# A change to a kernel

A Trainium2 kernel in raw Bass. Each change is traced through the code before it is run; then its result is given, and at the end why.

## The inputs

From the reference program:

~~~python
kernel_name = 'mk_hybrid_d1_jaxref_r4_891d67'
~~~

The reference program's inputs, by name, type and shape:

~~~text
L0_attn_a_x: float32 [8, 512, 256]
L0_attn_a_w_qkv: float32 [256, 3072]
L0_attn_a_w_out: float32 [1024, 256]
L0_attn_a_b_out: float32 [256]
L0_attn_b_w_aq: float32 [256, 8, 128]
L0_attn_b_w_ak: float32 [256, 8, 128]
L0_attn_b_w_av: float32 [256, 8, 128]
L0_attn_b_w_ao: float32 [8, 128, 256]
L0_ffn_norm_w: float32 [256]
L0_ffn_gate_w: float32 [8, 256]
L0_ffn_gate_b: float32 [8]
L0_ffn_mlp1_w: float32 [8, 512, 256]
L0_ffn_mlp1_b: float32 [8, 512]
L0_ffn_mlp2_w: float32 [8, 256, 256]
L0_ffn_mlp2_b: float32 [8, 256]
~~~

## The kernel

This version passes the check below. Parts that the changes do not touch are left out, as marked.

~~~python
from contextlib import ExitStack
from math import log2
import numpy as np
import concourse.bass as bass
from concourse import mybir
F32 = mybir.dt.float32
F32R = mybir.dt.float32r
I32 = mybir.dt.int32
U32 = mybir.dt.uint32
ALU = mybir.AluOpType
ACT = mybir.ActivationFunctionType
AX = mybir.AxisListType.X
NB, N, D = 8, 512, 256
TT = N // 128
NT = NB * TT
E, HID = 8, 256
NS = 2 * NT + E - 1
NSP = 72
WIDE = 1280
OFF = [0, 128, 384, 768]
PTO = [0, 512, 1024, 896]
LIMIT, ALPHA = 7.0, 1.702
C_ID, C_IOTA, C_TRI, C_P, C_TOK, C_I8 = 0, 128, 256, 384, 385, 417
C_N = 432
class Sem:
    def __init__(self, h, step):
        self.h, self.step, self.n = h, step, 0
    def tick(self):
        self.n += self.step
        return (self, self.n)
class Queue:
    def __init__(self):
        self.items, self.waited = [], {}
    def wait(self, *tokens):
        for t in tokens:
            if t is None:
                continue
            if isinstance(t, list):
                self.wait(*t)
                continue
            s, v = t
            if self.waited.get(id(s), 0) < v:
                self.waited[id(s)] = v
                self.items.append(lambda e, s=s, v=v: e.wait_ge(s.h, v))
    def go(self, fn, *tokens, sig=None):
        self.wait(*tokens)
        if sig is None:
            self.items.append(fn)
            return None
        t = sig.tick()
        self.items.append(lambda e: fn(e).then_inc(sig.h, sig.step))
        return t
    def play(self, e):
        for f in self.items:
            f(e)
def program(nc, T):
    ctx = ExitStack()
    PE, AC, DV, PO, SP = Queue(), Queue(), Queue(), Queue(), Queue()
    sems = {}
    def S(name, step=1):
        if name not in sems:
            sems[name] = Sem(ctx.enter_context(nc.semaphore(name)), step)
        return sems[name]
    def dma(dst, src, name, *tokens):
        return SP.go(lambda e: e.dma_start(dst, src), *tokens, sig=S(name, 16))
    def dram(name, shape):
        return nc.dram_tensor(name, shape, F32).ap()
    with ctx:
        def sb(name, shape, dt=F32, c=ctx):
            return c.enter_context(nc.sbuf_tensor(name, shape, dt))
        bank = [ctx.enter_context(nc.psum_tensor(f"bank{i}", [128, 512], F32)) for i in range(8)]
# ... lines 72 to 91 left out
        WO = sb("WO", [128, 8, D])
# ... lines 93 to 117 left out
        def load_raw(ph, last_proj):
            return [[dma(raw1[:, 4 * i:4 * i + 4], T["w1"][:, 4 * i:4 * i + 4], f"d_raw{ph}{i}", last_proj)
                     for i in range(2)], dma(raw2, T["w2"].rearrange("p x k n -> p (x k n)"), f"d_raw{ph}2", last_proj)]
# ... lines 121 to 134 left out
        def attention(ph, start, t_prev):
            A = ph == 0
            HU = 2 if A else 1
            KD = 64 if A else 128
            NU = NB * 8
            c = ExitStack()
            def b(name, shape, dt=F32):
                return sb(f"{name}_{ph}", shape, dt, c)
            with c:
                tab = b("tab", [128, 16, 512]) if A else b("tab", [128, 3, 512])
                X = b("X", [128, 2, TT, D])
# ... lines 146 to 149 left out
                V = b("V", [128, 2, TT, 512])
                NP = 3 if A else 2
                P = b("P", [128, NP, WIDE])
                PT = b("PT", [128, 2, WIDE])
                OT = b("OT", [128, 8, 512])
# ... lines 155 to 172 left out
                if A:
                    xl = xn
                else:
                    xl = b("xl", [128, TT, D])
                    rp = b("rp", [128, 2, 2, 512])
                    rf = b("rf", [128, 2, 512])
                    yg = b("yg", [128, 4, 2, D])
                jobs = []
                k0 = dma(X[:, 0], T["x"][0].rearrange("(t p) d -> p t d", p=128), "d_x0") if A else None
                if A:
                    for _ in split_weights(0, [OT[:, i] for i in range(8)], [None] * 8, None):
# ... lines 184 to 187 left out
                if start:
                    for q in (PE, AC, DV, PO):
                        q.wait(start)
                t_x, t_xT, xT_used = {}, {}, [None]
                t_q, t_v, qk_used, v_used = {}, {}, {}, {}
                p_ready, p_exp, p_used = {}, {}, {}
                pt_ready, pt_used, ot_used = {}, {}, {}
                bank_free = {i: None for i in range(8)}
                t_y, t_xpre = {}, {}
                B_Q, B_S, B_T, B_O, B_M = (0, 1), (2, 3), (4, 5), 6, 7
                cnt = {"s": 0, "t": 0}
                def tick(n=1):
                    while jobs and n:
                        n -= 1
                        if next(jobs[0], jobs) is jobs:
                            jobs.pop(0)
                def need(what, key):
                    while key not in what:
                        tick()
                def load_x(bt):
                    k = bt % 2
                    free = t_y.get(bt - 2)
                    if A and bt == 0:
                        t_x[bt] = k0
                        return
                    if A:
                        t_x[bt] = dma(X[:, k], T["x"][bt].rearrange("(t p) d -> p t d", p=128), f"d_x{k}", free)
                        return
                    prev = rD[0].rearrange("(b t p) d -> b p t d", p=128, t=TT)
                    tx = dma(X[:, k], prev[bt], f"d_x{k}", free)
                    for t in range(TT):
                        g = bt * TT + t
                        yield
                        a = DV.go(lambda e, k=k, t=t, g=g: e.scalar_tensor_tensor(
                            X[:, k, t], yg[:, t, 0], w1[:, g:g + 1], X[:, k, t], ALU.mult, ALU.add), tx, t_yg[g],
                            sig=S("v_cb"))
                        yg_free[t] = DV.go(lambda e, k=k, t=t, g=g: e.scalar_tensor_tensor(
                            X[:, k, t], yg[:, t, 1], w2[:, g:g + 1], X[:, k, t], ALU.mult, ALU.add), a, sig=S("v_cb"))
                    t_x[bt] = yg_free[TT - 1]
                t_yg, yg_free = {}, [None] * TT
                def gather_y(bt):
                    for t in range(TT):
                        g = bt * TT + t
                        for j in range(2):
                            t_yg[g] = PO.go(lambda e, t=t, j=j, g=g: e.indirect_dma_start(
                                yg[:, t, j, :], None, yD[0], bass.IndirectOffsetOnAxis(ap=dI[:, j, g:g + 1], axis=0)),
                                yg_free[t], t_prev, sig=S(f"d_yg{t}", 16))
                        yield
                def norm(src, dst, ready, free):
                    ts = None
                    for t in range(TT):
                        ts = DV.go(lambda e, t=t: e.bn_stats(st[:, t], src(t)), ready, sig=S("v_st"))
                        if t % 2:
                            yield
                    for t in range(TT):
                        ta = DV.go(lambda e, t=t: e.bn_aggr(mv[:, t], st[:, t]), ts, sig=S("v_ag"))
                    tp = PO.go(lambda e: e.tensor_scalar(ve[:], mv[:, :, 1], 1e-5, None, ALU.add), ta, sig=S("p_ve"))
                    tp = PO.go(lambda e: e.tensor_tensor(rstd[:], ve[:], mhalf[:], ALU.pow), tp, sig=S("p_rs"))
                    yield
                    yield
                    for t in range(TT):
                        tn = DV.go(lambda e, t=t: e.tensor_scalar(dst[:, t], src(t), mv[:, t, 0:1], rstd[:, t:t + 1],
                                                                  ALU.subtract, ALU.mult), tp, free, sig=S("v_xn"))
                        if t % 2:
                            yield
                    return tn
                t_xn, xn_used, xl_used = {}, [None], [None]
                def pre(bt):
                    k = bt % 2
                    tn = yield from norm(lambda t: X[:, k, t], xn, t_x[bt], xn_used[0])
                    t_xpre[bt] = tn
                    if A:
                        for t in range(TT):
                            t_xpre[bt] = PO.go(lambda e, t=t: e.tensor_tensor(X[:, k, t], X[:, k, t], bout[:], ALU.add),
                                               tn, sig=S("p_xb"))
                    t_xn[bt] = tn
                def transpose4(src, kc, ready):
                    for t in range(TT):
                        tp = PE.go(lambda e, t=t: e.transpose(bank[B_M][:, t * 128:(t + 1) * 128],
                                                             src[:, t, kc * 128:(kc + 1) * 128], ident),
                                   ready, bank_free[B_M], sig=S("m_tr") if t == TT - 1 else None)
                    return tp
                def xpose(bt, kc):
                    need(t_xn, bt)
                    tp = transpose4(xn, kc, t_xn[bt])
                    if kc == 1:
                        xn_used[0] = tp
                    a = AC.go(lambda e: e.copy(xTh[:, kc], bank[B_M][:]), tp, xT_used[0], sig=S("a_xT"))
                    v = DV.go(lambda e: e.tensor_tensor(xTl[:, kc], bank[B_M][:], xTh[:, kc].bitcast(F32),
                                                        ALU.subtract), a, xT_used[0], sig=S("v_xT"))
                    bank_free[B_M] = [v]
                    t_xT[bt] = [a, v]
                def mm3(out, lh, ll, rh, rl, first, last, sig, *tok):
                    PE.go(lambda e: e.matmul(out, lh, rh, start=first, stop=False), *tok)
                    PE.go(lambda e: e.matmul(out, lh, rl, start=False, stop=False))
                    return PE.go(lambda e: e.matmul(out, ll, rh, start=False, stop=last), sig=sig if last else None)
                def proj_v(u, ts4):
                    bt, p = divmod(u, 8)
                    g = u // 4
                    vk = g % 2
                    c0 = 2048 + (p // 4) * 512
                    for t in ts4:
                        bk = bank[B_Q[t % 2]]
                        ts = slice(t * 128, (t + 1) * 128)
                        for kc in range(2):
                            tp = mm3(bk[:], xTh[:, kc, ts], xTl[:, kc, ts], Wh[:, kc, c0:c0 + 512],
                                     Wl[:, kc, c0:c0 + 512], kc == 0, kc == 1, S("m_v"), wsplit[(ph, 4 + p // 4)], t_xT[bt],
                                     bank_free[B_Q[t % 2]])
                        a = AC.go(lambda e, t=t, bk=bk: e.copy(V[:, vk, t], bk[:]), tp, v_used.get(g - 2),
                                  sig=S("a_v"))
                        bank_free[B_Q[t % 2]] = [a]
                        t_v.setdefault(g, []).append(a)
                    xT_used[0] = tp
                def proj_qk(u, j):
                    bt, p = divmod(u, 8)
                    k = u % 2
                    H, L = ((Qh, Ql), (Kh, Kl))[j]
                    bk = bank[B_Q[j]]
                    c0 = j * 1024 + p * 128
                    for kc in range(2):
                        tp = mm3(bk[:], Wh[:, kc, c0:c0 + 128], Wl[:, kc, c0:c0 + 128], xTh[:, kc], xTl[:, kc],
                                 kc == 0, kc == 1, S("m_qk"), wsplit[(ph, 2 * j + p // 4)], t_xT[bt], bank_free[B_Q[j]])
                    xT_used[0] = tp
                    used = qk_used.get(u - 2)
                    t_q.setdefault(u, [])
                    if A:
                        sc = 0.125 if j == 0 else 1.0
                        a = AC.go(lambda e: e.activation(H[:, k], bk[:], ACT.Copy, scale=sc), tp, used, sig=S("a_qk"))
                        v = DV.go(lambda e: e.scalar_tensor_tensor(
                            L[:, k], bk[:], sc, H[:, k].bitcast(F32), ALU.mult, ALU.subtract), a, used, sig=S("v_qk"))
                        bank_free[B_Q[j]] = [v]
                        t_q[u] += [a, v]
                        return
                    rj = rp[:, j]
                    DV.go(lambda e: e.tensor_tensor(rj[:, 0], bk[:], tab[:, 1], ALU.mult), tp, rope_free[j], sig=S("v_rp"))
                    DV.go(lambda e: e.tensor_tensor(rj[0:64, 1], bk[64:128, :], tab[64:128, 2], ALU.mult), sig=S("v_rp"))
                    v = DV.go(lambda e: e.tensor_tensor(rj[64:128, 1], bk[0:64, :], tab[0:64, 2], ALU.mult),
                              sig=S("v_rp"))
                    bank_free[B_Q[j]] = [v]
                    g = PO.go(lambda e: e.tensor_tensor(rf[:, j], rj[:, 0], rj[:, 1], ALU.add), v, rf_free[j],
                              sig=S("p_rf"))
                    rope_free[j] = rope_done[j] = g
                def proj(u, early=lambda: None):
                    if u % 4 == 0:
                        early()
                        proj_v(u, range(TT))
                    proj_qk(u, 0)
                    if u % 4:
                        early()
                    proj_qk(u, 1)
                rope_done = [None, None]
                def rope_split(u):
                    k = u % 2
                    for j, (H, L) in enumerate(((Qh, Ql), (Kh, Kl))):
                        used = qk_used.get(u - 2)
                        a = AC.go(lambda e, H=H, j=j: e.copy(H[:, k], rf[:, j]), rope_done[j], used, sig=S("a_qk"))
                        l = PO.go(lambda e, H=H, L=L, j=j: e.tensor_tensor(
                            L[:, k], rf[:, j], H[:, k].bitcast(F32), ALU.subtract), a, used, sig=S("p_lo"))
                        rf_free[j] = [a, l]
                        t_q[u] += [a, l]
                rope_free, rf_free = [None, None], [None, None]
                def scores(h, between=()):
                    between = list(between)
                    u, hl = divmod(h, HU)
                    k = u % 2
                    r = slice(64 * hl, 64 * hl + 64) if A else slice(0, 128)
                    pb = h % NP
                    tb = tab[:, h % 16] if A else tab[:, 0]
                    for t in reversed(range(TT)):
                        s = B_S[cnt["s"] % 2]
                        cnt["s"] += 1
                        w = (t + 1) * 128
                        ts = slice(t * 128, w)
                        tp = mm3(bank[s][:, 0:w], Qh[r, k, ts], Ql[r, k, ts], Kh[r, k, 0:w], Kl[r, k, 0:w],
                                 True, True, S("m_s"), t_q[u], bank_free[s])
                        v = DV.go(lambda e, s=s, w=w, t=t: e.tensor_tensor_reduce(
                            out=P[:, pb, OFF[t]:OFF[t] + w], in0=bank[s][:, 0:w], in1=tb[:, 512 - w:512], scale=1.0,
                            scalar=-3e38, op0=ALU.add, op1=ALU.max, accum_out=mx[:, pb, t:t + 1]),
                            tp, t_tab, p_used.get(h - NP), sig=S("v_mx"))
                        bank_free[s] = [v]
                        if between:
                            between.pop(0)()
                        tick()
                    qk_used[u] = tp
                    sc = 1.0 if A else 1.0 / 128
                    t_nm[h] = DV.go(lambda e: e.tensor_scalar(nm[:, pb], mx[:, pb], -sc, None, ALU.mult), v, sig=S("v_nm"))
                t_nm = {}
                def exps(h):
                    pb = h % NP
                    sc = 1.0 if A else 1.0 / 128
                    for t in range(TT):
                        ps = P[:, pb, OFF[t]:OFF[t] + (t + 1) * 128]
                        a = AC.go(lambda e, ps=ps, t=t: e.activation(ps, ps, ACT.Exp, bias=nm[:, pb, t:t + 1], scale=sc,
                                                                     accum_out=rs[:, pb, t:t + 1]), t_nm[h], sig=S("a_exp"))
                    p_exp[h] = a
                def scale(h):
                    pb = h % NP
                    r = DV.go(lambda e: e.reciprocal(rc[:, pb], rs[:, pb]), p_exp[h], sig=S("v_rc"))
                    for t in range(TT):
                        ps = P[:, pb, OFF[t]:OFF[t] + (t + 1) * 128]
                        v = DV.go(lambda e, ps=ps, t=t: e.tensor_scalar(ps, ps, rc[:, pb, t:t + 1], None, ALU.mult),
                                  r, sig=S("v_sc"))
                    p_ready[h] = v
                def flip(h):
                    pb = h % NP
                    pt = h % 2
                    pt_ready[h] = []
                    def part(cs):
                        s = B_T[cnt["t"] % 2]
                        cnt["t"] += 1
                        at = 0
                        for cc in cs:
                            for t in range(cc, TT):
                                lastone = cc == cs[-1] and t == TT - 1
                                tp = PE.go(lambda e, at=at, s=s, t=t, cc=cc: e.transpose(
                                    bank[s][:, at:at + 128], P[:, pb, OFF[t] + cc * 128:OFF[t] + cc * 128 + 128], ident),
                                    p_ready[h], bank_free[s], sig=S("m_t") if lastone else None)
                                at += 128
                        dst = PT[:, pt, PTO[cs[0]]:PTO[cs[0]] + at]
                        x = AC.go(lambda e: e.copy(dst, bank[s][:, 0:at]), tp, pt_used.get(h - 2), sig=S("a_pt"))
                        bank_free[s] = [x]
                        p_used[h] = tp
                        pt_ready[h].append(x)
                    return [lambda cs=cs: part(cs) for cs in ((0,), (1, 3), (2,))]
                def attend(u):
                    bt, p = divmod(u, 8)
                    g = u // 4
                    vk = g % 2
                    o = bank[B_O]
                    for cc in range(TT):
                        for hl in range(HU):
                            h = u * HU + hl
                            col = (u % 4) * 128 + hl * 64
                            w = 512 - cc * 128
                            out = o[64 * hl:64 * hl + 64, cc * 128:512] if A else o[:, cc * 128:512]
                            lastone = cc == TT - 1 and hl == HU - 1
                            tp = PE.go(lambda e, out=out, cc=cc, col=col, h=h, w=w: e.matmul(
                                out, V[:, vk, cc, col:col + KD], PT[:, h % 2, PTO[cc]:PTO[cc] + w],
                                start=cc == 0, stop=cc == TT - 1), pt_ready[h], t_v[g], bank_free[B_O],
                                sig=S("m_o") if lastone else None)
                    for hl in range(HU):
                        pt_used[u * HU + hl] = tp
                    if u % 4 == 3:
                        v_used[g] = tp
                    a = AC.go(lambda e: e.copy(OT[:, p], o[:]), tp, ot_used.get(bt - 1), sig=S("a_o"))
                    bank_free[B_O] = [a]
                    if p == 7:
                        t_ot[bt] = a
                t_ot = {}
                t_x1 = {}
                def outproj(bt, half):
                    k = bt % 2
                    for t2 in range(2):
                        t = half * 2 + t2
                        for ch in range(8):
                            tp = PE.go(lambda e, t=t, t2=t2, ch=ch: e.matmul(
                                bank[B_M][:, t2 * 256:t2 * 256 + 256], OT[:, ch, t * 128:(t + 1) * 128], WO[:, ch],
                                start=ch == 0, stop=ch == 7), t_ot[bt], t_wo, bank_free[B_M],
                                sig=S("m_y") if t2 == 1 and ch == 7 else None)
                    if half == 1:
                        ot_used[bt] = tp
                    add_x(bt, half, tp)
                def add_x(bt, half, tp):
                    k = bt % 2
                    v = DV.go(lambda e: e.tensor_tensor(X[:, k, 2 * half:2 * half + 2], bank[B_M][:].rearrange(
                        "p (t d) -> p t d", t=2), X[:, k, 2 * half:2 * half + 2], ALU.add), tp, t_xpre[bt], sig=S("v_x1"))
                    bank_free[B_M] = [v]
                    if half:
                        t_x1[bt] = v
                hold = {"hh": None, "xs": None, "xl": None, "hT": None, "lg": None}
                t_hh = {}
                def gate_norm(bt):
                    k = bt % 2
                    tn = yield from norm(lambda t: X[:, k, t], xl, t_x1[bt], (xn_used if A else xl_used)[0])
                    for t in range(TT):
                        ta = AC.go(lambda e, t=t: e.activation(xs[:, t], xl[:, t], ACT.Square,
                                                               accum_out=ss[:, t:t + 1]), tn, hold["xs"], sig=S("a_ss"))
                    tg = PO.go(lambda e: e.tensor_scalar(ve[:], ss[:], 1.0 / D, float(np.finfo(np.float32).eps),
                                                         ALU.mult, ALU.add), ta, sig=S("p_v2"))
                    tg = PO.go(lambda e: e.tensor_tensor(r2[:], ve[:], mhalf[:], ALU.pow), tg, sig=S("p_r2"))
                    yield
                    yield
                    yield
                    for t in range(TT):
                        th = DV.go(lambda e, t=t: e.scalar_tensor_tensor(hh[:, t], xl[:, t], r2[:, t:t + 1], nw[:],
                                                                         ALU.mult, ALU.mult), tg, hold["hh"], sig=S("v_h"))
                        if t % 2:
                            yield
                    tx = PO.go(lambda e: e.tensor_tensor(xs[:], X[:, k], xl[:], ALU.add), ta, tn, sig=S("p_xs"))
                    (xn_used if A else xl_used)[0] = [th, tx]
                    t_y[bt] = [tx]
                    dh = dma(hD[ph].rearrange("(b t p) d -> b p t d", p=128, t=TT)[bt], hh[:], "d_h", th)
# ... lines 480 to 483 left out
                t_hT = {}
                def gate_flip(bt, kc):
                    need(t_hh, bt)
                    tp = transpose4(hh, kc, t_hh[bt])
                    a = AC.go(lambda e: e.copy(hT[:, kc], bank[B_M][:]), tp, hold["hT"], sig=S("a_hT"))
                    bank_free[B_M] = [a]
                    t_hT[bt] = a
                    if kc == 1:
                        hold["hh"] = hold["hh"] + [tp]
                def gate_top(bt):
                    for t in range(TT):
                        for kc in range(2):
                            tp = PE.go(lambda e, t=t, kc=kc: e.matmul(
                                bank[B_M][:, t * E:(t + 1) * E], hT[:, kc, t * 128:(t + 1) * 128], gw[:, kc],
                                start=kc == 0, stop=kc == 1), t_hT[bt], bank_free[B_M],
                                sig=S("m_lg") if t == TT - 1 and kc == 1 else None)
                    hold["hT"] = tp
                    v = DV.go(lambda e: e.tensor_tensor(lg[:], bank[B_M][:, 0:TT * E].rearrange("p (t k) -> p t k", k=E),
                                                        gb[:].rearrange("p (a k) -> p a k", a=1).broadcast_to(
                                                            [128, TT, E]), ALU.add), tp, hold["lg"], sig=S("v_lg"))
                    bank_free[B_M] = [v]
                    jobs.append(top(bt, v))
                def top(bt, v):
                    yield
                    for t in range(TT):
                        v1 = DV.go(lambda e, t=t: e.max(v8[:, t], lg[:, t]), v, sig=S("v_m8"))
                    yield
                    for t in range(TT):
                        v2 = DV.go(lambda e, t=t: e.max_index(i8[:, t], v8[:, t], lg[:, t]), v1, sig=S("v_i8"))
                    yield
                    v2 = DV.go(lambda e: e.tensor_copy(if8[:], i8[:]), v2, sig=S("v_if"))
                    v3 = DV.go(lambda e: e.tensor_tensor(dv[:], v8[:, :, 1], v8[:, :, 0], ALU.subtract), v1, sig=S("v_dv"))
                    g0 = bt * TT
                    io = cst[:, C_I8:C_I8 + E].rearrange("p (a k) -> p a k", a=1).broadcast_to([128, TT, E])
                    for j, M in enumerate((M1, M2)):
                        m = DV.go(lambda e, j=j, M=M: e.tensor_tensor(
                            M[:, g0:g0 + TT], io, if8[:, :, j:j + 1].broadcast_to([128, TT, E]), ALU.is_equal),
                            v2, sig=S("v_M"))
                    a = AC.go(lambda e: e.activation(dv[:], dv[:], ACT.Exp), v3, sig=S("a_ev"))
                    yield
                    yield
                    v4 = DV.go(lambda e: e.tensor_scalar(w1[:, g0:g0 + TT], dv[:], 1.0, None, ALU.add), a, sig=S("v_w"))
                    v5 = DV.go(lambda e: e.reciprocal(w1[:, g0:g0 + TT], w1[:, g0:g0 + TT]), v4, sig=S("v_w"))
                    v6 = DV.go(lambda e: e.tensor_tensor(w2[:, g0:g0 + TT], w1[:, g0:g0 + TT], dv[:], ALU.mult), v5,
                               sig=S("v_w"))
                    hold["lg"] = v6
                    t_M[bt] = m
                t_M = {}
                if not A:
                    jobs.append(gather_y(0))
                jobs.append(load_x(0))
                jobs.append(pre(0))
                xpose(0, 0)
                xpose(0, 1)
                proj(0)
                if not A:
                    rope_split(0)
                for h in range(HU):
                    scores(h)
                    exps(h)
                proj(1)
                if not A:
                    rope_split(1)
                for h in range(HU):
                    scale(h)
                PF = 2 if A else 3
                for u in range(NU):
                    bt, p = divmod(u, 8)
                    nx = bt + 1 < NB
                    if A and p == 2 and nx:
                        jobs.append(load_x(bt + 1))
                    if not A and p == 0:
                        if bt >= 1:
                            outproj(bt - 1, 0)
                    for hl in range(HU):
                        h = u * HU + hl
                        n = h + HU
                        if n < NU * HU:
                            scores(n, flip(h))
                        else:
                            for f in flip(h):
                                f()
                        if not A and u >= 1 and u + 2 < NU:
                            rope_split(u + 2)
                        if n < NU * HU:
                            exps(n)
                        if A and HU <= n - 1 < NU * HU:
                            scale(n - 1)
                        if A and u + 2 < NU:
                            if u % 4 == 2:
                                proj_v(u + 2, (2 * hl, 2 * hl + 1))
                            proj_qk(u + 2, hl)
                        if A and p == 0 and bt >= 1:
                            outproj(bt - 1, hl)
                    if not A and p == 0 and bt >= 1:
                        outproj(bt - 1, 1)
                    if p == 0 and bt >= 1:
                        jobs.append(gate_norm(bt - 1))
                    if not A and p == 0 and nx:
                        if bt == 0:
                            jobs.append(gather_y(1))
                        jobs.append(load_x(bt + 1))
                        jobs.append(pre(bt + 1))
                    if bt >= 1 and p == PF:
                        gate_flip(bt - 1, 0)
                    if u == 0 and not A:
                        proj(2)
                        rope_split(2)
                    early = (lambda: scale(n)) if not A and n < NU * HU else (lambda: None)
                    if A:
                        pass
                    elif u + 3 < NU:
                        proj(u + 3, early)
                    else:
                        early()
                    if bt >= 1:
                        if p == PF:
                            gate_flip(bt - 1, 1)
                        elif p == PF + 1:
                            gate_top(bt - 1)
                    if A and p == 3 and nx:
                        jobs.append(pre(bt + 1))
                    if p == (5 if A else 4) and nx:
                        xpose(bt + 1, 0)
                    if u == (NU - 3 if A else NU - 4):
                        t_raw[ph] = load_raw(ph, xT_used[0])
                    tick()
                    attend(u)
                    tick()
                    if p == (5 if A else 4) and nx:
                        xpose(bt + 1, 1)
                    if not A and p == 5 and bt + 2 < NB:
                        jobs.append(gather_y(bt + 2))
                bt = NB - 1
                outproj(bt, 0)
                outproj(bt, 1)
                jobs.append(gate_norm(bt))
                gate_flip(bt, 0)
                gate_flip(bt, 1)
                gate_top(bt)
                need(t_M, bt)
                t_M = t_M[bt]
            ends = [S(n) for n in sems if n[0] in "mavpd"]
            return [(s, s.n) for s in ends if s.n], t_M
        def experts(ph, t_end, t_M, last):
            c = ExitStack()
            def b(name, shape, dt=F32):
                return sb(f"{name}f_{ph}", shape, dt, c)
            with c:
                W1h = b("W1h", [128, E, 2, 512], F32R)
                W1l = b("W1l", [128, E, 2, 512], F32R)
                W2 = b("W2", [128, E, 2, D])
                BR = b("BR", [2, E * 768], F32R)
# ... lines 637 to 653 left out
                G = b("G", [128, 4, D])
# ... lines 655 to 660 left out
                AT = b("AT", [128, 2, 2, 128])
                Y = b("Y", [128, 2, D])
                for q in (PE, AC, DV, PO, SP):
                    q.wait(t_end)
                v = DV.go(lambda e: e.tensor_tensor(Ms[:], M1[:], M2[:], ALU.add), t_M, sig=S("r_v"))
# ... lines 666 to 672 left out
                for k in range(E):
                    vs = DV.go(lambda e, k=k: e.tensor_tensor_scan(inc[:, :, k], one[:], Tt[:, :, k], 0.0,
                                                                  ALU.mult, ALU.add), v, von, sig=S("r_v"))
                v1 = DV.go(lambda e: e.tensor_scalar(n8[:, 0], inc[:, NT - 1], 127.0, None, ALU.add), vs, sig=S("r_v"))
                v1 = DV.go(lambda e: e.tensor_copy(ni[:], n8[:, 0]), v1, sig=S("r_v"))
                v1 = DV.go(lambda e: e.tensor_single_scalar(ni[:], ni[:], 7, ALU.arith_shift_right), v1, sig=S("r_v"))
                v1 = DV.go(lambda e: e.tensor_copy(n8[:, 1], ni[:]), v1, sig=S("r_v"))
                v1 = DV.go(lambda e: e.tensor_tensor_scan(n8[:, 2], one[:, 0:E], n8[:, 1], 0.0, ALU.mult, ALU.add), v1,
                           sig=S("r_v"))
                t_inc = v1
                v1 = DV.go(lambda e: e.tensor_tensor(n8[:, 3], n8[:, 2], n8[:, 1], ALU.subtract), v1, sig=S("r_v"))
                v1 = DV.go(lambda e: e.tensor_scalar(n8[:, 3], n8[:, 3], 128.0, None, ALU.mult), v1, sig=S("r_v"))
                v2 = DV.go(lambda e: e.tensor_tensor(tmp[:], inc[:], Tt[:], ALU.subtract), vs, sig=S("r_v"))
                v2 = DV.go(lambda e: e.tensor_tensor(tmp[:].rearrange("p t k -> p (t k)"), bank[0][:, 0:256],
                                                     tmp[:].rearrange("p t k -> p (t k)"), ALU.add), v2, sig=S("r_v"))
                v2 = DV.go(lambda e: e.tensor_tensor(tmp[:], tmp[:], n8[:, 3:4].broadcast_to([128, NT, E]), ALU.add),
                           v2, v1, sig=S("r_v"))
                for j, M in enumerate((M1, M2)):
                    v3 = DV.go(lambda e, M=M: e.tensor_tensor(tm2[:], M[:], tmp[:], ALU.mult), v2, sig=S("r_v"))
                    v2 = DV.go(lambda e, j=j: e.reduce_sum(dF[:, j], tm2[:], AX), v3, sig=S("r_v"))
                v2 = DV.go(lambda e: e.tensor_copy(dI[:], dF[:]), v2, sig=S("r_v"))
                t_dI = v2
                v2 = DV.go(lambda e: e.tensor_single_scalar(ia[:], dI[:], 7, ALU.arith_shift_right), v2, sig=S("r_v"))
                v2 = DV.go(lambda e: e.tensor_copy(fa[:], ia[:]), v2, sig=S("r_v"))
                v2 = DV.go(lambda e: e.scalar_tensor_tensor(fb[:], fa[:], -128.0, dF[:], ALU.mult, ALU.add), v2, sig=S("r_v"))
                v4 = DV.go(lambda e: e.tensor_tensor(
                    se[:], cst[0:1, C_IOTA:C_IOTA + NSP].rearrange("p (s a) -> p s a", a=1).broadcast_to([1, NSP, E]),
# ... lines 700 to 736 left out
                def gather(a):
                    t_g[a] = PO.go(lambda e: e.indirect_dma_start(G[:, a % 4], None, hD[ph], bass.IndirectOffsetOnAxis(
                        ap=idx[:, a:a + 1], axis=0)), t_idx, g_free.get(a - 4), sig=S(f"d_g{a % 4}", 16))
# ... lines 740 to 757 left out
                    def f(e):
                        r = e.value_load(etab[0:1, a:a + 1], min_val=0, max_val=E - 1)
                        ex = bass.ds(r, 1)
                        bias = BR[:, 0:E * 512].rearrange("q (x n) -> q x n", x=E)
                        e.matmul(bk[:], on2[:], bias[:, ex].rearrange("q x n -> q (x n)"), start=True, stop=False)
                        for kc in range(2):
                            wh = W1h[:, ex, kc].rearrange("p x n -> p (x n)")
                            wl = W1l[:, ex, kc].rearrange("p x n -> p (x n)")
                            e.matmul(bk[:], XTh[:, k, kc], wh, start=False, stop=False)
                            e.matmul(bk[:], XTh[:, k, kc], wl, start=False, stop=False)
                            i = e.matmul(bk[:], XTl[:, k, kc], wh, start=False, stop=kc == 1)
                        return i
# ... lines 770 to 785 left out
                def flip_a(a):
                    k = a % 2
                    bk = bank[BA[k]]
                    for kc in range(2):
                        tp = PE.go(lambda e, kc=kc: e.transpose(bk[:, kc * 128:(kc + 1) * 128],
                                                               ac[:, k, kc * 128:(kc + 1) * 128], ident),
                                   t_ac[a], bf[BA[k]], sig=S("f_a") if kc else None)
                    at_free[a] = tp
                    src = bk[:, 0:256].rearrange("p (a b) -> p a b", a=2)
                    x = AC.go(lambda e: e.copy(AT[:, k], src), tp, t_dn.get(a - 2), sig=S("a_at"))
                    bf[BA[k]] = [x]
                    t_at[a] = x
                t_dn = {}
                def down(a):
# ... lines 800 to 802 left out
                    def f(e):
                        r = e.value_load(etab[0:1, a:a + 1], min_val=0, max_val=E - 1)
                        ex = bass.ds(r, 1)
                        bias = BR[:, E * 512:E * 768].rearrange("q (x n) -> q x n", x=E)
                        e.matmul(bk[:, 0:D], on2[:], bias[:, ex].rearrange("q x n -> q (x n)"), start=True, stop=False)
                        for kc in range(2):
                            i = e.matmul(bk[:, 0:D], AT[:, k, kc], W2[:, ex, kc].rearrange("p x n -> p (x n)"),
                                         start=False, stop=kc == 1)
                        return i
                    tp = PE.go(f, sig=S("f_dn"))
                    t_dn[a] = tp
                    x = AC.go(lambda e: e.copy(Y[:, k], bk[:, 0:D]), tp, y_free.get(a - 2), sig=S("a_y"))
                    bf[BY[k]] = [x]
                    y_free[a] = dma(y_out[a], Y[:, k], f"d_y{k}", x)
# ... lines 817 to 823 left out
                for a in range(NS):
                    flip_a(a)
                    if a % 4 == 3:
                        next(more, None)
                    if a == 52 and not last:
                        wo_free[0] = dma(WO[:], T["wo"][1], "d_wo1")
                    if a + 3 < NS:
# ... lines 831 to 837 left out
                if last:
# ... lines 839 to 843 left out
                    for g in range(NT):
# ... lines 845 to 850 left out
                        x = DV.go(lambda e, s=s, g=g: e.scalar_tensor_tensor(
                            xr[:, s], yg[:, s, 0], w1[:, g:g + 1], xr[:, s], ALU.mult, ALU.add), tx, ty, sig=S("v_fin"))
                        x = DV.go(lambda e, s=s, g=g: e.scalar_tensor_tensor(
                            xr[:, s], yg[:, s, 1], w2[:, g:g + 1], xr[:, s], ALU.mult, ALU.add), x, sig=S("v_fin"))
                        o_free[s] = AC.go(lambda e, s=s, g=g: e.dma_start(outv[g], xr[:, s]), x, sig=S(f"d_out{s}", 16))
                    SP.wait(o_free)
                    AC.wait(o_free)
            ends = [(s, s.n) for n, s in sems.items() if s.n]
            return ends, t_yd
# ... lines 860 to 865 left out
        def _(e):
            SP.play(e)
        @block.scalar
        def _(e):
            AC.play(e)
        @block.vector
        def _(e):
            DV.play(e)
        @block.gpsimd
        def _(e):
            PO.play(e)
        @block.tensor
        def _(e):
            PE.play(e)
def constants():
    f = np.float32
    cst = np.zeros((128, C_N), f)
    p = np.arange(128)
    cst[:, C_ID:C_ID + 128] = np.eye(128)
    cst[:, C_IOTA:C_IOTA + 128] = p[None, :]
    cst[:, C_TRI:C_TRI + 128] = p[:, None] < p[None, :]
    cst[:, C_P] = p
    cst[:, C_TOK:C_TOK + NT] = np.arange(NT)[None, :] * 128 + p[:, None]
    cst[:, C_I8:C_I8 + 8] = np.arange(8)[None, :]
    start = 2 ** (-2 ** (-(log2(16) - 3)))
    slopes = np.array([start * start ** i for i in range(16)], f)
    c = np.arange(512)
    rel = -np.abs((c[None, :] - 384) - p[:, None]).astype(f)
    seen = (c[None, :] - 384) <= p[:, None]
    alibi = np.where(seen[None], rel[None] * slopes[:, None, None], f(-1e30)).astype(f)
    half = 64
    dims = np.arange(half, dtype=f)
    freq = np.power(f(10000.0), -dims / f(half)).astype(f)
    rad = np.arange(N, dtype=f)[:, None] * freq[None, :]
    cos, sin = np.cos(rad).astype(f).T, np.sin(rad).astype(f).T
    rope = np.zeros((128, 3, 512), f)
    rope[:, 0] = np.where(seen, f(0), f(-1e32))
    rope[:, 1] = np.concatenate([cos, cos])
    rope[:, 2] = np.concatenate([sin, -sin])
    return {"c_cst": cst, "c_alibi": np.ascontiguousarray(alibi.transpose(1, 0, 2)), "c_rope": rope}
def kernel(**inputs):
    import numpy as _np
    import concourse.bacc as _bacc
    from concourse import mybir as _mybir
    from concourse.bass_utils import run_bass_kernel_spmd as _run
    g = {k[3:]: _np.asarray(v) for k, v in inputs.items()}
    def rows(w):
        k = w.shape[0] // 128
        return _np.ascontiguousarray(w.reshape(k, 128, -1).transpose(1, 0, 2))
    arrays = dict(constants())
    arrays["x"] = g["attn_a_x"]
# ... lines 917 to 932 left out
    for name, a in arrays.items():
        a = _np.ascontiguousarray(a)
        feed[f"in_{name}"] = a
        t[name] = nc.dram_tensor(f"in_{name}", a.shape, _mybir.dt.from_np(a.dtype), kind="ExternalInput").ap()
    t["out"] = nc.dram_tensor("out_0", (NB, N, D), F32, kind="ExternalOutput").ap()
# ... lines 938 to 944 left out
~~~

## The check

Each version is built for the chip and then run in the instruction-level simulator with its race detector on. The run must end, and the outputs must be finite and agree with the reference within bounds. A version can fail by a data race, a semaphore race, a deadlock, NaN or inf, wrong values, a read of memory that it has not written, or a refusal by the build. The simulator fills memory that was never written with NaN and refuses most reads of bytes that still belong to an earlier tile. The race detector takes semaphore waits and drains, with what follows from them, as order. Queue order serves between TensorE's matmuls and transposes, except in the row-tile case below; on another engine it does not order a compute instruction's write after an earlier compute instruction's read, whatever the distance. It also counts as data races, when nothing orders them, two engines on one PSUM bank and 32-partition quadrant, reads included; two matmuls from different row tiles of one tiling mode into one bank and quadrant; and two Pool instructions in which different Q7 cores both read or both write the same 16 partitions, the cores being counted from each operand's start partition. A wait on an engine's compute instruction covers its earlier compute instructions. Most reads of SBUF or PSUM bytes last written under another tensor's name are refused, padding included.

## Change 1, to the kernel above

~~~diff
--- before.py
+++ after.py
@@ -232,7 +232,9 @@
                             t_yg[g] = PO.go(lambda e, t=t, j=j, g=g: e.indirect_dma_start(
                                 yg[:, t, j, :], None, yD[0], bass.IndirectOffsetOnAxis(ap=dI[:, j, g:g + 1], axis=0)),
                                 yg_free[t], t_prev, sig=S(f"d_yg{t}", 16))
-                        yield
+                            yield
+                            if bt:
+                                yield
                 def norm(src, dst, ready, free):
                     ts = None
                     for t in range(TT):
@@ -293,8 +295,8 @@
                             tp = mm3(bk[:], xTh[:, kc, ts], xTl[:, kc, ts], Wh[:, kc, c0:c0 + 512],
                                      Wl[:, kc, c0:c0 + 512], kc == 0, kc == 1, S("m_v"), wsplit[(ph, 4 + p // 4)], t_xT[bt],
                                      bank_free[B_Q[t % 2]])
-                        a = AC.go(lambda e, t=t, bk=bk: e.copy(V[:, vk, t], bk[:]), tp, v_used.get(g - 2),
-                                  sig=S("a_v"))
+                        a = DV.go(lambda e, t=t, bk=bk: e.tensor_copy(V[:, vk, t], bk[:]), tp, v_used.get(g - 2),
+                                  sig=S("v_v"))
                         bank_free[B_Q[t % 2]] = [a]
                         t_v.setdefault(g, []).append(a)
                     xT_used[0] = tp
@@ -311,12 +313,13 @@
                     used = qk_used.get(u - 2)
                     t_q.setdefault(u, [])
                     if A:
-                        sc = 0.125 if j == 0 else 1.0
-                        a = AC.go(lambda e: e.activation(H[:, k], bk[:], ACT.Copy, scale=sc), tp, used, sig=S("a_qk"))
-                        v = DV.go(lambda e: e.scalar_tensor_tensor(
-                            L[:, k], bk[:], sc, H[:, k].bitcast(F32), ALU.mult, ALU.subtract), a, used, sig=S("v_qk"))
-                        bank_free[B_Q[j]] = [v]
-                        t_q[u] += [a, v]
+                        a = AC.go(lambda e: e.copy(H[:, k], bk[:]), tp, used, sig=S("a_qk"))
+                        def low():
+                            v = DV.go(lambda e: e.tensor_tensor(L[:, k], bk[:], H[:, k].bitcast(F32), ALU.subtract), a,
+                                      used, sig=S("v_qk"))
+                            bank_free[B_Q[j]] = [v]
+                            t_q[u].extend([a, v])
+                        lows.append(low)
                         return
                     rj = rp[:, j]
                     DV.go(lambda e: e.tensor_tensor(rj[:, 0], bk[:], tab[:, 1], ALU.mult), tp, rope_free[j], sig=S("v_rp"))
@@ -365,16 +368,18 @@
                             scalar=-3e38, op0=ALU.add, op1=ALU.max, accum_out=mx[:, pb, t:t + 1]),
                             tp, t_tab, p_used.get(h - NP), sig=S("v_mx"))
                         bank_free[s] = [v]
+                        if lows and h > 1:
+                            lows.pop(0)()
                         if between:
                             between.pop(0)()
                         tick()
                     qk_used[u] = tp
-                    sc = 1.0 if A else 1.0 / 128
+                    sc = 0.125 if A else 1.0 / 128
                     t_nm[h] = DV.go(lambda e: e.tensor_scalar(nm[:, pb], mx[:, pb], -sc, None, ALU.mult), v, sig=S("v_nm"))
-                t_nm = {}
+                t_nm, lows = {}, []
                 def exps(h):
                     pb = h % NP
-                    sc = 1.0 if A else 1.0 / 128
+                    sc = 0.125 if A else 1.0 / 128
                     for t in range(TT):
                         ps = P[:, pb, OFF[t]:OFF[t] + (t + 1) * 128]
                         a = AC.go(lambda e, ps=ps, t=t: e.activation(ps, ps, ACT.Exp, bias=nm[:, pb, t:t + 1], scale=sc,
@@ -538,10 +543,16 @@
                 proj(0)
                 if not A:
                     rope_split(0)
+                while lows:
+                    lows.pop(0)()
                 for h in range(HU):
                     scores(h)
                     exps(h)
                 proj(1)
+                if A:
+                    proj_qk(2, 0)
+                while lows:
+                    lows.pop(0)()
                 if not A:
                     rope_split(1)
                 for h in range(HU):
@@ -558,8 +569,9 @@
                     for hl in range(HU):
                         h = u * HU + hl
                         n = h + HU
+                        more = [lambda: xpose(bt + 1, 1)] if A and p == 5 and hl == 1 and nx else []
                         if n < NU * HU:
-                            scores(n, flip(h))
+                            scores(n, flip(h) + more)
                         else:
                             for f in flip(h):
                                 f()
@@ -569,12 +581,16 @@
                             exps(n)
                         if A and HU <= n - 1 < NU * HU:
                             scale(n - 1)
-                        if A and u + 2 < NU:
-                            if u % 4 == 2:
-                                proj_v(u + 2, (2 * hl, 2 * hl + 1))
-                            proj_qk(u + 2, hl)
+                        if A and u % 4 == 2 and u + 2 < NU:
+                            proj_v(u + 2, (2 * hl, 2 * hl + 1))
+                        if A and u + 2 + hl < NU:
+                            proj_qk(u + 2 + hl, 1 - hl)
+                        if A and p == 5 and hl == 0 and nx:
+                            xpose(bt + 1, 0)
                         if A and p == 0 and bt >= 1:
                             outproj(bt - 1, hl)
+                        if A and p == PF and bt >= 1 and hl == 0:
+                            gate_flip(bt - 1, 0)
                     if not A and p == 0 and bt >= 1:
                         outproj(bt - 1, 1)
                     if p == 0 and bt >= 1:
@@ -584,7 +600,7 @@
                             jobs.append(gather_y(1))
                         jobs.append(load_x(bt + 1))
                         jobs.append(pre(bt + 1))
-                    if bt >= 1 and p == PF:
+                    if not A and bt >= 1 and p == PF:
                         gate_flip(bt - 1, 0)
                     if u == 0 and not A:
                         proj(2)
@@ -601,16 +617,18 @@
                             gate_flip(bt - 1, 1)
                         elif p == PF + 1:
                             gate_top(bt - 1)
-                    if A and p == 3 and nx:
+                    if A and p == 2 and nx:
                         jobs.append(pre(bt + 1))
-                    if p == (5 if A else 4) and nx:
+                    if not A:
+                        tick()
+                    if not A and p == 4 and nx:
                         xpose(bt + 1, 0)
                     if u == (NU - 3 if A else NU - 4):
                         t_raw[ph] = load_raw(ph, xT_used[0])
                     tick()
                     attend(u)
                     tick()
-                    if p == (5 if A else 4) and nx:
+                    if not A and p == 4 and nx:
                         xpose(bt + 1, 1)
                     if not A and p == 5 and bt + 2 < NB:
                         jobs.append(gather_y(bt + 2))
@@ -892,7 +910,7 @@
     c = np.arange(512)
     rel = -np.abs((c[None, :] - 384) - p[:, None]).astype(f)
     seen = (c[None, :] - 384) <= p[:, None]
-    alibi = np.where(seen[None], rel[None] * slopes[:, None, None], f(-1e30)).astype(f)
+    alibi = np.where(seen[None], rel[None] * slopes[:, None, None] * f(8), f(-1e30)).astype(f)
     half = 64
     dims = np.arange(half, dtype=f)
     freq = np.power(f(10000.0), -dims / f(half)).astype(f)
~~~

### Trace

1. Hunks in order.
 - `gather_y`: a yield after each gather, and another when `bt` is nonzero; touches `yg` and `d_yg{t}` issue points.
 - `proj_v`: the V copy moves from AC to DV, semaphore `v_v` replacing `a_v`; banks 0 and 1.
 - `proj_qk` (A): `H` becomes an unscaled copy; the DV part becomes `low()`, appended to `lows`. It carries the `bank_free[B_Q[j]]` and `t_q[u]` updates.
 - `scores`/`exps`: one low popped per `t` if `h > 1`; scale becomes 0.125.
 - Prologue: pops after `proj(0)`; `proj_qk(2, 0)` after `proj(1)`, then pops.
 - Main loop: `xpose(bt+1, 1)` inside the scores of the hl=1 trip; `proj_qk(u+2+hl, 1-hl)`; `xpose(bt+1, 0)` and `gate_flip` moved; bank 7.
 - `pre(bt+1)` queued at p=2; phase-1 ticks and the xpose place changed.
 - `alibi` multiplied by 8.

2. `gather_y`: could more yields lose a gather before its user? `load_x(bt)` sits behind it in `jobs`, and `tick` only runs `jobs[0]`, so `t_yg[g]` is set before `load_x` reads it. For the final trip `j` = 1, `t_yg[g]` holds the later count of `d_yg{t}` (a multiple of 16 covering both gathers). `yg_free[t]` is read at issue, and `load_x(bt)` for the earlier batch is queued ahead: `gather_y(bt + 2)` is appended at p=5, after `load_x(bt + 1)` at p=0. Closed.

3. V copy on DV: `e.tensor_copy(V[:, vk, t], bk[:])` reads fp32 PSUM and writes fp32 SBUF, both open to VectorE. It waits `tp` and `v_used.get(g - 2)`, and its token enters `bank_free` and `t_v[g]`; `attend` waits `t_v[g]`. The name `v_v` begins with v, so `ends` includes it. Closed.

4. Scaling: previously (0.125 q)·k + alibi; now (q·k + 8·alibi) · 0.125, with `nm` = -0.125·max. Equal apart from rounding; the mask 8-fold is not applied because `-1e30` stands outside the product, and -1.25e29 still gives exp 0. Closed.

5. Steady-state order of lows. Iteration u=8: hl=0 runs `scores(18)` (unit 9), which pops the low of Q(10) left by iteration 7. Then `proj_qk(10, 1)` writes bank 1 and appends a low. hl=1 runs `scores(19)`, which pops K(10)'s low; then `proj_qk(11, 0)` writes bank 0. Iteration 9 starts with `scores(20)` for unit 10: `t_q[10]` holds both Q and K tokens. Is the Q(11) slot free? `used = qk_used.get(9)` was set by `scores(19)`, the last head of unit 9. K(10) uses `qk_used[8]`, complete in iteration 7. Closed.

6. `proj_v` among the lows: at u=10, hl=0, `scores(22)` has emptied the list before `proj_v(12, (0, 1))` takes banks 0 and 1; at hl=1 `scores(23)` has popped K(12) before `proj_v(12, (2, 3))`. `bank_free` is current in both. Last trip: at u=61, `proj_qk(63, 1)` is appended at hl=0 and popped by `scores(125)`; `u + 2 + hl < NU` stops Q(64). No low is left over. Closed.

7. The prologue, phase 0. `proj(0)` runs `proj_v(0, range(4))`, then `proj_qk(0, 0)` and `proj_qk(0, 1)`. The `while lows` loop pops both, so `bank_free[0] = [v_qk count 1]` and `bank_free[1] = [v_qk count 2]`, before `scores(0)` reads `t_q[0]`. Heads 0 and 1 pop nothing, and nothing is pending. Closed.

8. Next `proj(1)`: `u % 4` is 1, so `proj_qk(1, 0)` writes bank 0 on PE after `bank_free[0]` (v_qk 1), AC copies bank 0 into `Qh[:, 1]` (a_qk 3), and its low goes to `lows`. `proj_qk(1, 1)` does the same with bank 1. At this point `bank_free[0]` is still v_qk 1, as in phase 0 only `low` contains `bank_free[B_Q[j]] = [v]`.

9. Then, before any pop, `if A: proj_qk(2, 0)` issues `mm3(bk[:], Wh..., xTh...)` with `bk = bank[B_Q[0]]`, the same bank 0, all 128 partitions and 512 columns. Its PE tokens are `wsplit[(0, 0)]`, `t_xT[0]` and `bank_free[0]`. The last is v_qk 1, already waited, so `Queue.wait` adds nothing. Does any other PE wait order it? Between the Q(1) matmuls and these stand only the K(1) matmuls, with `wsplit[(0, 2)]`, `t_xT[0]` and v_qk 2. None covers a_qk 3 or the DV read of Q(1).

10. Could the readers be ordered ahead otherwise? The AC copy of Q(1) waits m_qk for Q(1) and then reads bank 0. The low for Q(1), `L[:, k], bk[:], H[:, k].bitcast(F32)`, is queued on DV afterwards and waits only `a`. PE never waits for either before writing Q(2) into bank 0. `used` for unit 2 is given to AC and DV only. So PE's write of bank 0 is unordered against an AC read and a DV read on all quadrants. The Trainium skill's PSUM page says two engines on one bank and quadrant at once collide, and asks for a semaphore guard per bank. Moreover the subtraction for Q(1) can see Q(2)'s product, which would spoil `Ql[:, 1]`. The missing wait is on every schedule.

11. Remaining places. At u=5, K(7) is projected at hl=0, then `xpose(1, 0)`; `scores(13, flip(11) + more)` has three flips plus one xpose for four `t` trips, all popped; Q(8) follows in `proj_qk(8, 0)` with the new `t_xT[1]`. The xpose copies wait `xT_used[0]`, set by K(7). `pre(bt+1)` queued at p=2 comes after `load_x(bt+1)` and `gate_norm(bt-1)`, so `xn_used[0]` and `t_xn` come in order. `gate_flip(bt - 1, 0)` at p=2 uses bank 7 through `bank_free[B_M]`. The part of `gate_norm` that sets `t_hh` is left out, but `need(t_hh, bt)` ticks until it is set. These close.

12. Weighing: no wait cycle appears, since every low waits an AC copy that waits an earlier PE matmul. Operands are legal and no space grows. The first fault reached is in the phase-0 prologue, bank 0: the Q(2) matmul against the AC and DV reads of Q(1). Wrong values could follow from the same place, but the unordered accesses are there on every schedule and are met first. The forecast is a data race.

Verdict before the run: it fails with a data race (chance of passing: 3 in 100).

### Result

The version failed with a data race.

~~~text
PsumBankConflict: PSUM bank conflict (core 0): Activation READ(bank0) and the earlier PE WRITE(bank0) both use PSUM bank 0, partitions 0-31, and nothing orders them: the earlier instruction is PE instruction #86 and engine Activation is only synchronized with PE instructions through #74.
Prior Instruction I-16655 :  PE Matmult out=[dt.float32@bank0_set:[[512, 128], [1, 512]]] in=[dt.float32r@xTh_0_set+512:[[1024, 128], [1, 512]], dt.float32r@Wl_set+3328:[[6144, 128], [1, 128]]] start_tensor_calc=False stop_tensor_calc=True tile_size=(128, 128) tile_position=(0, 0)  update:S[m_qk]++1
Current Instruction I-753 : ACT TensorCopy wait:S[m_qk]>=3 out=[dt.float32r@q0_0_set+512:[[1024, 128], [1, 512]]] in=[dt.float32@bank0_set:[[512, 128], [1, 512]]]  update:S[a_qk]++1
  F
~~~

## Trying a fix

Steps 8 to 10 found it: PE #86 ends Q(2), since `Wl_set+3328` is 3072 + 2 * 128. The Activation copy into `q0_0_set+512`, waiting `m_qk` >= 3, is Q(1)'s, ordered only through PE #74. Popping `proj(1)`'s lows before `proj_qk(2, 0)` refreshes `bank_free[0]`.

~~~diff
--- before.py
+++ after.py
@@ -550,8 +550,8 @@
                     exps(h)
                 proj(1)
+                while lows:
+                    lows.pop(0)()
                 if A:
                     proj_qk(2, 0)
-                while lows:
-                    lows.pop(0)()
                 if not A:
                     rope_split(1)
~~~

PE now waits for Q(1)'s subtraction, which follows its copy, before writing bank 0. Q(2)'s low stays pending through the prologue; `scores(2)` pops it before `proj_qk(3, 0)` reuses bank 0, as in every later iteration, and `used` from `qk_used[0]` is already set. No space or operand changes. The remaining risk is a later fault in the moved transposes, the phase-1 job order or a left-out line; the printed token chains close. Chance of passing: 88 in 100.

The patched version passed the check.

The pass confirms the new order in the simulator; the patched version was not run on a chip. It cures the fault and adds no order beyond what bank 0 needs. Q(2)'s matmuls can no longer overlap Q(1)'s copy and subtraction. "as in every later iteration" is too wide: from u = 61 no further Q is projected. At u = 2 `proj_v(4, ...)` reuses bank 0 before `proj_qk(5, 0)` does, but it too comes after `scores(6)` has popped Q(4)'s low. No other printed place needs the same repair.

## Why change 1 failed

The deciding rule is that two engines on one bank and quadrant need an order; it stands in the message and in the Trainium skill's PSUM page. Before the change, `proj_qk` set `bank_free[B_Q[j]] = [v]` at once, and the prologue had no Q(2) projection. A chip would be exposed too: a collision gives error 1004 and wrong data, and without overlap the Q(1) copy or subtraction may read Q(2)'s product (not run).

The trace in hindsight. The forecast was right, with the right cause; steps 9 and 10 decided it and hold. The message confirms the AC read against the PE write. It does not name the DV read of the same bank, so that conflict rests on the code. The pass of the patched version supports the closings of steps 2 to 7 and 11 in the simulator. Step 11 left the `t_hh` lines of `gate_norm` open, since they are left out, and relied on `need(t_hh, bt)`.

To carry over. When the update of a bank's free token moves into a deferred closure, check at every producer for that bank, moved or not and the prologue included, that the closure has run before the producer reads the token, or that another wait orders the bank's readers ahead of the write.
